# A change to a kernel

A Trainium2 kernel in raw Bass. Each change is traced through the code before it is run; then its result is given, and at the end why.

## The inputs

From the reference program:

~~~python
kernel_name = 'mk_seq_postln_d1_jaxref_r4_e3fa3f'
~~~

The reference program's inputs, by name, type and shape:

~~~text
L0_attn_x: float32 [4, 1024, 256]
L0_attn_w_wave: float32 [256, 24]
L0_attn_b_wave: float32 [24]
L0_attn_w_query: float32 [256, 128]
L0_attn_b_query: float32 [128]
L0_attn_key_weight: float32 [16]
L0_attn_w_se1: float32 [256, 64]
L0_attn_b_se1: float32 [64]
L0_attn_w_se2: float32 [64, 256]
L0_attn_b_se2: float32 [256]
L0_attn_w_out: float32 [256, 256]
L0_ffn_ln1_w: float32 [256]
L0_ffn_ln1_b: float32 [256]
L0_ffn_w_qkv: float32 [256, 768]
L0_ffn_w_proj: float32 [256, 256]
L0_ffn_ln2_w: float32 [256]
L0_ffn_ln2_b: float32 [256]
L0_ffn_gate_w: float32 [256, 8]
L0_ffn_gate_b: float32 [8]
L0_ffn_w1: float32 [8, 256, 1024]
L0_ffn_w2: float32 [8, 1024, 256]
~~~

## The kernel

This version passes the check below. Parts that the changes do not touch are left out, as marked.

~~~python
import concourse.bass as bass
from concourse import mybir
from contextlib import ExitStack
F32 = mybir.dt.float32
BF16 = mybir.dt.bfloat16
I32 = mybir.dt.int32
U16 = mybir.dt.uint16
ALU = mybir.AluOpType
ACT = mybir.ActivationFunctionType
AX = mybir.AxisListType
P = 128
B, L, C = 4, 1024, 256
TOKENS = B * L
TILES = TOKENS // P
BT = L // P
KC = C // P
WH, POS, REACH = 8, 16, 16
WINDOWS = 17 * P + 4 * 2 * 16
WD = C // WH
STEPS = 2 * REACH + 1
NW = 3 * WH + WH * POS
SE = C // 4
H, DK = 16, 16
E, HID = 8, 1024
MT = TILES + E - 1
REGION = TOKENS + P
ROW = 2 * C + 4
EPS = 1e-5
class Chain:
    def __init__(self, eng, sem, base=0):
        self.eng, self.sem, self.base, self.n = eng, sem, base, 0
# ... lines 32 to 40 left out
def build(nc, io, dr):
    with ExitStack() as top:
        sems = {}
        def sem(name):
            assert name not in sems
            sems[name] = top.enter_context(nc.semaphore(name))
            return sems[name]
        def sb(ctx, name, shape, dt=F32):
            return ctx.enter_context(nc.sbuf_tensor(name, shape, dt))
        def ps(ctx, name, shape, dt=F32):
            return ctx.enter_context(nc.psum_tensor(name, shape, dt))
        ident = sb(top, "ident", [P, P])
        identb = sb(top, "identb", [P, P], BF16)
# ... lines 54 to 59 stand in the diff
            par["alpha"] = sb(wave, "par_alpha", [P, TILES, WH])
            par["beta"] = sb(wave, "par_beta", [P, TILES, WH])
            weights = sb(wave, "ws_A", [P, WH // 2, WINDOWS])
# ... lines 63 to 69 stand in the diff
        w_in = sem("experts_in")
        first_in = sb(top, "first_y", [P, 4, C]), sb(top, "first_y0", [P, 4, C])
        first_loaded = sem("pg_y_in"), [sem(f"pg_y0_in{i}") for i in range(2)]
        yn, y_out = [sb(top, f"at_yn{i}", [P, 8, 2, 2 * DK]) for i in range(2)], [sem(f"at_y_out{i}") for i in range(2)]
# ... lines 74 to 80 stand in the diff
        expert, at = sb(top, "expert", [1, MT], I32), sb(top, "tile_row", [1, MT], I32)
        row, row_in = [sb(top, f"ex_row{i}", [P, ROW]) for i in range(8)], [sem(f"ex_row_in{i}") for i in range(8)]
# ... lines 83 to 89 stand in the diff
    zeroed, made = sem("ident_zeroed"), sem("ident_made")
    with nc.Block() as block:
        @block.gpsimd
        def _(pool):
            nc.gpsimd.memset(ident[:], 0.0).then_inc(zeroed, 1)
            pool.wait_ge(zeroed, 1)
            nc.gpsimd.affine_select(out=ident[:], in_=ident[:], compare_op=ALU.not_equal, fill=1.0, base=0,
# ... lines 97 to 101 left out
class Grid:
    NK = REACH + 1
    FAR = 100
    def __init__(self, sb, weights):
        words = weights[:].rearrange("p h n -> p (h n)")
        self.steps = sb("grid_steps", [P, STEPS])
        self.ks = sb("grid_ks", [P, self.NK], BF16)
        self.far = sb("grid_far", [P, self.NK], BF16)
        self.spread = words[:, 0:1024].rearrange("p (n k) -> p n k", k=REACH)
        self.tanhs = words[:, 1024:1792].rearrange("p (t n h) -> p t n h", n=3, h=WH)
        self.qk = words[:, 1792:2048].rearrange("p (t h) -> p t h", h=WH)
def project_waves(nc, sem, sb, ps, io, ident, lpos, grid):
    xb = [sb(f"pw_x{i}", [P, BT, C]) for i in range(2)]
# ... lines 115 to 117 left out
    bias = sb("pw_bias", [P, NW])
# ... lines 119 to 123 left out
    w_in, x_in = sem("wave_w_in"), [sem(f"wave_x_in{i}") for i in range(2)]
    turned, evac, mm = sem("wave_x_turned"), sem("wave_xT_ready"), sem("wave_projected")
    made = sem("grid_made")
    biased, silued, tanhed, qprod, qkd = (sem("wave_" + n) for n in ("biased", "silued", "tanhed", "qk_products", "qk_summed"))
# ... lines 128 to 130 left out
    def row(a, n):
        return a.rearrange("(o n) -> o n", o=1).to_broadcast([P, n])
    with nc.Block() as block:
# ... lines 134 to 159 left out
        def _(a):
# ... lines 161 to 171 left out
            for b in range(B):
# ... lines 173 to 180 left out
                at = tanhs[:, b * BT:(b + 1) * BT, :, :]
# ... lines 182 to 185 left out
        def _(pe):
# ... lines 187 to 196 left out
            for b in range(B):
# ... lines 198 to 207 left out
                last.then_inc(mm, 1)
        @block.vector
        def _(dve):
            def evacuate(b):
                dve.wait_ge(turned, b + 1)
                if b >= 2:
                    dve.wait_ge(mm, b - 1)
                nc.vector.tensor_copy(xT[b % 2][:, 0, :], pT[:, 0, :]).then_inc(evac, 1)
            evacuate(0)
            dve.wait_ge(w_in, 5 * 16)
            for b in range(B):
                if b + 1 < B:
                    evacuate(b + 1)
                dve.wait_ge(mm, b + 1)
                if b:
                    dve.wait_ge(silued, b)
                nc.vector.tensor_tensor(pre[:].rearrange("p (s t) n -> p s t n", t=2), pW3,
                                        bias[:].unsqueeze(1).unsqueeze(1).to_broadcast([P, BT // 2, 2, NW]),
                                        ALU.add).then_inc(biased, 1)
                dve.wait_ge(silued, b + 1)
                nc.vector.tensor_tensor(prod[:].rearrange("p t (h d) -> p (t h) d", h=WH),
                                        act[:, :, 3 * WH:NW].rearrange("p t (h d) -> p t h d", h=WH),
                                        kw[:].unsqueeze(1).to_broadcast([P, BT * WH, POS]).rearrange("p (t h) d -> p t h d", h=WH),
                                        ALU.mult).then_inc(qprod, 1)
                dve.wait_ge(qprod, b + 1)
# ... lines 233 to 239 stand in the diff
    G = 4
    QUAD = WH // 2
# ... lines 242 to 247 left out
    WTOT = sum(width[0])
    assert WTOT == sum(width[1]) == WINDOWS
    slots = [[(j, r) for j in range(BT) for r in range(G) if j in near(g, r)] for g in range(2)]
    NS = len(slots[0])
# ... lines 252 to 254 left out
    NCH = 3
    UCH = NCH * (1 + WH)
    WMAX = max(map(max, width))
    RING = 3
    KSTEPS, KSTEP0 = 3, 6
    FULL0, FREE0, READY0, MM0, OUT0, ROUNDED0 = 2 * UCH, RING, WH * G, 2, 2, 2
    XLOADS = 16 * (1 + 2 * WH)
    assert UCH % RING == 0
    def chunk(h, c):
        n = NS + (G if h is None or h % QUAD == QUAD - 1 else 0)
        return range(n * c // NCH, n * (c + 1) // NCH)
    def home(h, s):
# ... lines 267 to 292 stand in the diff
        GL = LANES // GROUPS
        hold = [t[:].rearrange("p s l -> p (s l)") for t in AT]
# ... lines 295 to 306 left out
        slope, top = (am[:, :, w, :].rearrange("p g (h t) -> p g h t", t=TILES) for w in range(2))
# ... lines 308 to 326 left out
        with nc.Block() as block, nc.allow_non_contiguous_dma(reason="per-channel vectors"):
            @block.sync
            def _(sp):
                def load_x(b):
                    if b >= 2:
                        sp.wait_ge(mm, MM0 + (b - 1) * 4)
                    sp.dma_start(xb[b % 2][:], x[b]).then_inc(x_in[b % 2], 16)
                    for h in range(WH):
                        p = h % QUAD * 2 * EDGE
                        of_head = x[b, :, :, h * WD:(h + 1) * WD]
                        sp.dma_start(xe[b % 2][p:p + EDGE, NEAR + 1:BT, h, :], of_head[P - EDGE:P, 0:BT - NEAR - 1, :]).then_inc(x_in[b % 2], 16)
                        sp.dma_start(xe[b % 2][p + EDGE:p + 2 * EDGE, 0:BT - NEAR - 1, h, :], of_head[0:EDGE, NEAR + 1:BT, :]).then_inc(x_in[b % 2], 16)
# ... lines 339 to 344 stand in the diff
                for dst, src in later:
                    sp.dma_start(dst, src).then_inc(later_in, 16)
                store(0, 0)
                for i in range(B - 1):
                    store(i * 2, 1)
                    store(i * 2 + 1, 0)
                    store(i * 2 + 1, 1)
                    if i + 2 < B:
# ... lines 353 to 362 stand in the diff
                nc.gpsimd.iota(rows[:, EDGE:EDGE + L], pattern=[[1, L]], base=0, channel_multiplier=0,
                               allow_small_or_imprecise_dtypes=True).then_inc(rows_made, 1)
                nc.gpsimd.memset(rows[:, 0:EDGE], OUTSIDE).then_inc(rows_made, 1)
                nc.gpsimd.memset(rows[:, EDGE + L:2 * EDGE + L], OUTSIDE).then_inc(rows_made, 1)
                for e in xe:
# ... lines 368 to 371 left out
                def unit(n, g):
                    pool.wait_ge(full, FULL0 + (n - 1) * UCH + NCH)
                    for r in range(G):
                        pool.wait_ge(kstep, KSTEP0 + (n * G + r + 1) * KSTEPS)
                        nc.gpsimd.tensor_tensor(HE[:, r, :, :, :], edges(HB[:], [0, QUAD], g, r), none, ALU.add).then_inc(hit_edge, 1)
                    for q in range(2):
                        pool.wait_ge(full, FULL0 + (n - 1) * UCH + NCH * (1 + QUAD * (q + 1)))
                        for r in range(G):
                            pool.wait_ge(ready, READY0 + (n * WH + QUAD * q + QUAD - 1) * G + r + 1)
                            nc.gpsimd.tensor_tensor(AE[q][:, r, :, :, :], edges(A[:], [WTOT, QUAD], g, r), none, ALU.add).then_inc(edge, 1)
# ... lines 382 to 387 left out
            def _(a):
                a.sem_inc(ready, READY0)
                a.sem_inc(acc_out, OUT0)
                def locate(n, g, r):
                    t = slice(n * G + r, n * G + r + 1)
                    a.wait_ge(rounded, n * G + r + 1)
                    nc.scalar.activation(raw[r % 2][:, 0:width[g][r]], mrows(g, r), ACT.Identity,
                                         bias=par["mid"][:, t], scale=par["invf"][:, t]).then_inc(raw_ready, 1)
                def place(n, g, r):
                    w, t = width[g][r], slice(n * G + r, n * G + r + 1)
                    a.wait_ge(rounded, ROUNDED0 + n * G + r + 1)
                    nc.scalar.activation(pos[r % 2][:, 0:w], step[r % 2][:, 0:w], ACT.Identity,
                                         bias=par["lpos"][:, t], scale=par["freq"][:, t]).then_inc(placed, 1)
                def exps(n, g, h):
# ... lines 402 to 404 left out
                    for r in range(G):
# ... lines 406 to 408 left out
                        nc.scalar.activation(A[:, h % QUAD, cols(g, r)], KB[g][:, cols(g, r)], ACT.Exp,
                                             bias=par["beta"][:, t, h], scale=par["alpha"][:, t, h]).then_inc(ready, 1)
# ... lines 411 to 436 left out
                nc.scalar.activation(P_[:, :, 0].rearrange("p (g n) -> p g n", g=GROUPS), am[:, :, 1, :], ACT.Exp, scale=-1.0).then_inc(powers, 1)
                a.wait_ge(ranges, SPACED)
                nc.scalar.activation(env, reach, ACT.Exp, scale=-1.0).then_inc(powers, 1)
# ... lines 440 to 456 left out
                for i in range(B - 1):
                    unit(i * 2 + 1, 1, False, False)
# ... lines 459 to 464 stand in the diff
                v = nc.vector
                dve.sem_inc(free, FREE0)
# ... lines 467 to 469 left out
                def steps(n, g, r, link):
                    w, k = width[g][r], n * G + r
                    t, u = slice(n * G + r, n * G + r + 1), r % 2
                    if link == 0:
                        dve.wait_ge(raw_ready, k + 1)
                        v.tensor_scalar(step[u][:, 0:w], raw[u][:, 0:w], MAGIC, MAGIC, ALU.add, ALU.subtract).then_inc(whole, 1)
# ... lines 476 to 482 left out
                    elif link == LATER:
                        dve.wait_ge(placed, k + 1)
                        v.scalar_tensor_tensor(out=pos[u][:, 0:w], in0=pos[u][:, 0:w], scalar=par["phase"][:, t],
                                               in1=mrows(g, r), op0=ALU.add, op1=ALU.subtract).then_inc(kstep, 1)
                    elif link == LATER + 1:
                        dve.wait_ge(kstep, KSTEP0 + k * KSTEPS + 1)
                        dve.wait_ge(full, FULL0 + (n - 1) * UCH + NCH)
# ... lines 490 to 571 left out
                v.tensor_tensor(top, top, m2, ALU.max).then_inc(ranges, 1)
                v.tensor_tensor(reach, over(gain, NK), along(grid.ks), ALU.mult).then_inc(ranges, 1)
# ... lines 574 to 583 left out
                v.tensor_tensor(lanes(par["alpha"][:]), slope, heads(gain), ALU.subtract)
                dve.wait_ge(powers, LOGGED)
                v.scalar_tensor_tensor(out=lanes(par["beta"][:]), in0=top, scalar=-1.0, in1=lnD,
                                       op0=ALU.mult, op1=ALU.subtract).then_inc(ranges, 1)
                unit(0, 0, True, False)
                for i in range(B - 1):
# ... lines 590 to 595 stand in the diff
                pe.sem_inc(mm, MM0)
                def turn(n, g, h, c):
                    if c == 0 and h is None:
                        pe.wait_ge(kstep, KSTEP0 + (n + 1) * G * KSTEPS)
                    elif c == 0:
                        pe.wait_ge(ready, READY0 + (n * WH + h + 1) * G)
                    q = (c if h is None else NCH * (1 + h) + c)
                    pe.wait_ge(free, n * UCH + q + 1)
# ... lines 604 to 609 left out
                    for s in m:
                        to = slice((s - m[0]) * P, (s - m[0] + 1) * P)
                        if s < NS:
                            j, r = slots[g][s]
                            at = off[g][r] + EDGE + (j - near(g, r)[0]) * P
# ... lines 615 to 623 left out
                def products(n, g, hq, i):
                    at = n // 2 % 2
                    order = [j for j in range(BT) if any(jj == j for jj, _ in slots[g])]
                    if i == 0:
                        pe.wait_ge(free, FREE0 + n * UCH + NCH * (1 + QUAD * (hq + 1)))
                        pe.wait_ge(acc_out, OUT0 + (n - 1) * 2 + hq + 1)
                        for r in range(G):
                            for h4 in range(QUAD):
                                nc.tensor.matmul(acc[hq][h4 * WD:(h4 + 1) * WD, r * P:(r + 1) * P],
                                                 xe[at][:, G * g + r, QUAD * hq + h4, :],
                                                 AT[hq][:, home(QUAD - 1, NS + r), :], start=(r == 0), stop=False)
                        return
                    j = order[i - 1]
                    rs = [r for jj, r in slots[g] if jj == j]
                    s = slots[g].index((j, rs[0]))
                    for h4 in range(QUAD):
                        h = QUAD * hq + h4
                        last = nc.tensor.matmul(acc[hq][h4 * WD:(h4 + 1) * WD, rs[0] * P:(rs[-1] + 1) * P],
                                                xb[at][:, j, h * WD:(h + 1) * WD],
                                                AT[hq][:, home(h, s):home(h, s) + len(rs), :],
                                                start=False, stop=(i == len(order)))
                    if i == len(order):
                        last.then_inc(mm, 1)
                NJ = 1 + G + NEAR
                AT0, AT1 = (18, 19, 21, 22, 24, 25, 26), (5, 7, 8, 10, 11, 13, 14)
                assert NCH * 5 + RING <= AT0[0] and RING <= AT1[0] and len(AT0) == len(AT1) == NJ
                def unit(n, g, first, last):
                    for q in range(UCH):
# ... lines 652 to 654 left out
                        if q in AT0:
                            if q == AT0[0] and g == 0:
                                pe.wait_ge(x_in[n // 2 % 2], XLOADS * (n // 4 + 1))
# ... lines 658 to 672 left out
                for j in range(GROUPS):
                    pe.wait_ge(ranges, weighed(j))
                    for k in range(NK):
                        last = nc.tensor.matmul(acc[1][:, j * GL:(j + 1) * GL], ident[:], X[:, k, j * GL:(j + 1) * GL],
# ... lines 677 to 679 left out
                unit(0, 0, True, False)
                for i in range(B - 1):
# ... lines 682 to 689 stand in the diff
    FULL = ROWS + 3
    RING = 4
# ... lines 692 to 698 left out
def attention_buffers(sem, sb):
# ... lines 700 to 709 left out
    a.one_rows, a.red, a.mxmm, a.topped, a.topT, a.split, a.rows_in = (sem("at_" + n) for n in (
        "ones", "reduced", "maxima", "top", "topT", "top_split", "top_rows"))
    return a
def gate_weights(sb, io):
    wse1, wse2, wout = sb("gp_wse1", [P, KC, SE]), sb("gp_wse2", [2 * SE, KC, P]), sb("gp_wout", [P, KC, C])
    wqkv, bse1, bse2 = sb("gp_wqkv", [P, KC, 3 * C]), sb("gp_bse1", [2 * SE, 1]), sb("gp_bse2", [P, KC])
    ln_w, ln_b = sb("gp_lnw", [P, KC]), sb("gp_lnb", [P, KC])
    loads = [(wse1[:], io["L0_attn_w_se1"].rearrange("(k p) n -> p k n", p=P)),
             (wse2[0:SE], io["L0_attn_w_se2"].rearrange("s (k p) -> s k p", p=P)),
             (wse2[SE:], io["L0_attn_w_se2"].rearrange("s (k p) -> s k p", p=P)),
             (wout[:], io["L0_attn_w_out"].rearrange("(k p) n -> p k n", p=P)),
             (wqkv[:], io["L0_ffn_w_qkv"].rearrange("(k p) n -> p k n", p=P)),
             (bse1[0:SE], io["L0_attn_b_se1"].rearrange("(s o) -> s o", o=1)),
             (bse1[SE:], io["L0_attn_b_se1"].rearrange("(s o) -> s o", o=1)),
             (bse2[:], io["L0_attn_b_se2"].rearrange("(k p) -> p k", p=P)),
# ... lines 725 to 741 stand in the diff
    seen, warm = sb("gp_seen", [P, 1]), sb("gp_warm", [P, 1])
    ve, rs, vn, rs2 = (sb("gp_" + n, [P, T]) for n in ("ve", "rs", "vn", "rs2"))
    zT = sb("gp_zT", [P, KC, N])
    rest = [sb(f"gp_rest{i}", [P, N]) for i in range(4)]
    split = [sb(f"gp_split{i}", [P, 3, N], BF16) for i in range(4)]
    vb = sb("gp_v", [P, T, H, 2 * DK])
    pA, pO, pM = ps("gp_pA", [P, KC, N]), ps("gp_pO", [P, T, C]), ps("gp_pM", [P, N])
    p1, pE = pA[:, 0, 0:HALF], pO[:].rearrange("p (h k) c -> p h k c", k=KC)
    negT = pM[0:att.PIECES, 0:P]
    LATE = [pM[:], pO[:, 0:2, :].rearrange("p t c -> p (t c)"), pO[:, 2:4, :].rearrange("p t c -> p (t c)")]
# ... lines 752 to 759 stand in the diff
    y_out, v_out, s_out = att.y0_out, att.v_out, att.split_out
    INV = 6
    oT_d = dr["outT"].rearrange("(k p) n -> p k n", p=P)
    x_d = io["L0_attn_x"].rearrange("b l c -> (b l) c")
    WAITS = 16 * (len(weights) + 2)
    def tokens(d, i):
        return d[bass.ds(i * N, N), :].rearrange("(t p) c -> p t c", p=P)
    def ahead(eng, chunk):
        chunk(0, None, True)
        chunk(1, 0, True)
        for i in range(2, CHUNKS - 1):
            chunk(i, i - 1, True)
        chunk(CHUNKS - 1, CHUNKS - 2, False)
    with nc.Block() as block, nc.allow_non_contiguous_dma(reason="per-channel vectors"):
# ... lines 774 to 785 stand in the diff
                sp.dma_start(dst.rearrange("s (k p) n -> k p s n", p=P)[q % 2, :, :, bass.ds(c * N, N)],
                             split[q][:]).then_inc(s_out[q], 16)
            def store_v(c):
                sp.wait_ge(vd, c * 2 + 2)
                sp.dma_start(tokens(dr["v"], c), vb[:].rearrange("p t h d -> p t (h d)")).then_inc(v_out, 16)
            def load_scores(u):
# ... lines 792 to 797 left out
                for n, (pq, pk) in enumerate(att.STACK):
                    rows = slice(n * DK, (n + 1) * DK)
                    sp.dma_start(att.qst[u][rows, :, :], part(dr["qs"], pq)).then_inc(att.ld[u], 16)
                    sp.dma_start(att.kst[u][rows, :, :], part(dr["ks"], pk)).then_inc(att.ld[u], 16)
                sp.dma_start(att.vst[u][:].rearrange("p t h d -> p t (h d)"),
                             dr["v"][0:L, u * (4 * DK):(u + 1) * (4 * DK)].rearrange("(t p) n -> p t n", p=P)).then_inc(att.v_in[u], 16)
            def chunk(i, prev):
# ... lines 805 to 811 left out
                if i + 2 < CHUNKS:
                    load_sums(i + 2)
                sp.wait_ge(y0d, i * T + T)
                sp.dma_start(tokens(dr["y0"], i), y0[:]).then_inc(y_out, 16)
# ... lines 816 to 825 stand in the diff
                chunk(i, i - 1)
            sp.wait_ge(att.split, att.TOPS)
            for n in range(3):
                sp.dma_start(att.qst[0][att.ROWS + n:att.ROWS + n + 1, :, :].rearrange("o h (t n) -> o (h t) n", t=BT),
                             att.top3[0][:, n, :]).then_inc(att.rows_in, 16)
            for q in range(4):
                store_split(CHUNKS - 1, q)
# ... lines 833 to 844 stand in the diff
                for k in range(KC):
                    a.wait_ge(se2, i * EXCITES + EXCITES)
                    nc.scalar.activation(th[:, k, :].rearrange("p (h n) -> p h n", h=2), pE[:, :, k, :], ACT.Tanh, bias=hb2[:, k:k + 1], scale=0.5).then_inc(tanhed, 1)
            def output(i):
                a.wait_ge(outed, i + 1)
                a.wait_ge(added, i)
                nc.scalar.activation(so[:], pO[:], ACT.Silu, scale=0.5).then_inc(silu3, 1)
            def z(i):
                a.wait_ge(turned, i + 1)
                for k in range(KC):
                    nc.scalar.activation(zT[:, k, :], pA[:, k, :], ACT.Identity, bias=ln_b[:, k:k + 1],
                                         scale=ln_w[:, k:k + 1]).then_inc(zd, 1)
            def top(c, q):
                a.wait_ge(part, c * PARTS + q + 1)
                a.wait_ge(s_out[q], c * 16)
                a.activation(split[q][:, 0, :], pQ[q % 3][:], ACT.Copy, scale=DK ** -0.5 if q < 2 else 1.0).then_inc(hi, 1)
                a.wait_ge(left, c * 4 + q + 1)
                a.activation(split[q][:, 1, :], rest[q][:], ACT.Copy).then_inc(midd, 1)
            def values(c, q):
                a.wait_ge(part, c * PARTS + q + 1)
                a.wait_ge(v_out, c * 16)
                a.copy(vb[:, 2 * (q - 4):2 * (q - 4) + 2, :, 0:DK],
                       pQ[q % 3][:].rearrange("p (t h d) -> p t h d", t=2, h=H)).then_inc(vd, 1)
            def chunk(i, prev, more):
                output(i)
                if prev is not None:
                    top(prev, 0)
                if more:
                    gate_in(i + 1)
                if prev is not None:
                    top(prev, 1)
                    top(prev, 2)
                if more:
                    gate_out(i + 1)
                if prev is not None:
                    top(prev, 3)
# ... lines 881 to 888 stand in the diff
            for q in range(4, 6):
                values(CHUNKS - 1, q)
            nc.scalar.activation(warm[:], hb2[:, 0:1], ACT.Exp)
# ... lines 892 to 899 stand in the diff
                    dve.wait_ge(lo, (c - 1) * 4 + q + 1)
                v.scalar_tensor_tensor(out=rest[q][:], in0=pQ[q % 3][:], scalar=DK ** -0.5 if q < 2 else 1.0,
# ... lines 902 to 904 left out
                v.tensor_tensor(split[q][:, 2, :], rest[q][:], split[q][:, 1, :], ALU.subtract).then_inc(lo, 1)
            def gate_sums(i):
# ... lines 907 to 913 stand in the diff
                w, m = n // att.MAXIMA, n % att.MAXIMA
                dve.wait_ge(att.mxmm, n + 1)
# ... lines 916 to 929 left out
                v.tensor_tensor(t[:, 2, :], att.tail[:], t[:, 1, :], ALU.subtract).then_inc(att.split, 1)
            def chunk(i, prev, more):
# ... lines 932 to 938 stand in the diff
                dve.wait_ge(stats, i * T + T)
                v.tensor_copy(seen[:], st[:, T - 1, 0:1]).then_inc(waited, 1)
                for t in range(T):
# ... lines 942 to 949 left out
                if i:
                    dve.wait_ge(y_out, i * 16)
# ... lines 952 to 956 left out
                for t in range(T):
                    dve.wait_ge(y0d, i * T + t + 1)
# ... lines 959 to 964 left out
                if more:
                    gate_sums(i + 1)
                peaks(i, 6, 7)
                if prev is not None:
                    remain(prev, 3)
# ... lines 970 to 976 stand in the diff
            split_tops()
            peak(att.MAXIMA)
            peak(att.MAXIMA + 1)
            for q in range(4):
                remain(CHUNKS - 1, q)
# ... lines 982 to 984 left out
            low(CHUNKS - 1, 3)
# ... lines 986 to 988 left out
        def _(pool):
            g = nc.gpsimd
            g.memset(eps[:], EPS).then_inc(ones, 1)
            g.memset(power[:], -0.5).then_inc(ones, 1)
            g.memset(vb[:, :, :, DK:2 * DK], 1.0).then_inc(ones, 1)
            pool.wait_ge(ones, 3)
            for k in att.kst:
                g.memset(k[att.ROWS:att.FULL, :, :], 1.0).then_inc(att.one_rows, 1)
            pool.wait_ge(att.one_rows, att.RING)
            def chunk(i):
                c = Chain(pool, inv, i * INV)
                pool.wait_ge(aggred, i * T + T)
                pool.wait_ge(n1d, i * T)
# ... lines 1002 to 1010 left out
        def _(pe):
            pe.wait_ge(w_in, WAITS)
            def parts(c, q):
# ... lines 1014 to 1023 left out
                else:
                    for t in range(2):
                        for k in range(KC):
                            tile = 2 * (q - 4) + t
                            last = nc.tensor.matmul(pQ[q % 3][:, t * C:(t + 1) * C], zT[:, k, tile * P:(tile + 1) * P],
# ... lines 1029 to 1035 stand in the diff
                    pe.wait_ge(zd, (i - 1) * KC)
                for k in range(KC):
                    for h in range(2):
                        last = nc.tensor.matmul(pA[h * SE:(h + 1) * SE, 0, 0:HALF], wse1[:, k, :],
                                                oT[:, bass.ds(i % 2, 1), k, h * HALF:(h + 1) * HALF], start=(k == 0), stop=(k == KC - 1))
                last.then_inc(se1, 1)
            def excite(i):
                pe.wait_ge(silu1, i + 1)
                if i:
                    pe.wait_ge(silu3, i)
                for k in range(KC):
                    for h in range(2):
                        nc.tensor.matmul(pE[:, h, k, :], wse2[h * SE:(h + 1) * SE, k, :],
                                         s1[h * SE:(h + 1) * SE, :], start=True, stop=True).then_inc(se2, 1)
            def peak(n):
# ... lines 1051 to 1054 left out
                if w:
                    pe.wait_ge(silu3, CHUNKS)
# ... lines 1057 to 1067 left out
            def chunk(i, prev, more):
# ... lines 1069 to 1077 left out
                last.then_inc(outed, 1)
# ... lines 1079 to 1095 left out
                pe.wait_ge(silu1, i + 2 if more else i + 1)
                for t in range(T):
                    pe.wait_ge(n1d, i * T + t + 1)
# ... lines 1099 to 1106 stand in the diff
            nc.tensor.transpose(negT, att.top_[:], ident[:]).then_inc(att.topT, 1)
# ... lines 1108 to 1110 left out
            for q in range(PARTS):
                parts(CHUNKS - 1, q)
# ... lines 1113 to 1115 left out
def attention(nc, sem, sb, ps, io, dr, ident, w2, w_in, later, later_in, first_in, first_loaded, yn, y_out, att):
    UNITS = B * H // 2
    STACK, ROWS, FULL, RING, LOADS = att.STACK, att.ROWS, att.FULL, att.RING, att.LOADS
    PIECES, MAXIMA, TOPS, TURN, PER = att.PIECES, att.MAXIMA, att.TOPS, att.TURN, att.PER
    HALF = L // 2
    CHUNKS = TOKENS // HALF
# ... lines 1122 to 1126 left out
    topped, topT, split, rows_in = att.topped, att.topT, att.split, att.rows_in
# ... lines 1128 to 1134 left out
    oed, oT, yd, rd = (sem("at_" + n) for n in ("acc_out", "outT", "y", "rden"))
    negT = pm[0:PIECES, 0:2, :, :].rearrange("p t h d -> p (t h d)")
    with nc.Block() as block, nc.allow_non_contiguous_dma(reason="per-channel vectors"):
# ... lines 1138 to 1287 left out
        def _(pe):
# ... lines 1289 to 1311 left out
            def values(w, u, s):
# ... lines 1313 to 1315 left out
                for p in range(2):
                    for h in range(2):
                        at = (2 * p + h) * 2 * DK
# ... lines 1319 to 1355 left out
def projection_weights(sb, io):
    wp, gw, gb = sb("pg_wproj", [P, KC, C]), sb("pg_gw", [P, KC, E]), sb("pg_gb", [P, E])
    ln_w, ln_b = sb("pg_lnw", [P, KC]), sb("pg_lnb", [P, KC])
    loads = [(wp[:], io["L0_ffn_w_proj"].rearrange("(k p) n -> p k n", p=P)),
             (gw[:], io["L0_ffn_gate_w"].rearrange("(k p) n -> p k n", p=P)),
             (gb[:], io["L0_ffn_gate_b"].rearrange("(o n) -> o n", o=1).to_broadcast([P, E])),
# ... lines 1362 to 1368 stand in the diff
    T = max(SIZES)
    N = T * P
    INV = 2
    wp, gw, gb, ln_w, ln_b = weights
    yc = first_in[0]
    y0 = [first_in[1], sb("pg_y0", [P, T, C])]
    yT, zT = sb("pg_yT", [P, KC, N]), sb("pg_zT", [P, KC, N])
    RING = 4
# ... lines 1377 to 1379 left out
    hot, lower, ones = sb("pg_hot", [P, T, E], BF16), sb("pg_lower", [P, P], BF16), sb("pg_ones", [P, P], BF16)
    back, next_, region = sb("pg_back", [P, E]), sb("pg_next", [P, E]), sb("pg_region", [P, E])
    place, mine, slotf = sb("pg_place", [P, T, E]), sb("pg_mine", [P, T, E]), sb("pg_slotf", [P, T])
    slot = sb("pg_slot", [P, TILES], I32)
    padrow, pad = sb("pg_padrow", [P, ROW]), sb("pg_pad", [1, E], I32)
    tiles, start, hop = sb("pg_tiles", [1, E]), sb("pg_start", [1, E]), sb("pg_hop", [1, E])
# ... lines 1386 to 1392 stand in the diff
    pC = ps("pg_pC", [P, T + 1, E])
    summed, numbered, hotd, counted, placed, padded, route, table = (sem("pg_" + n) for n in (
# ... lines 1395 to 1398 left out
    consts = sem("pg_consts")
    y_in, y0_in = first_loaded
    turned, yTd, outed, added, stats, waited, aggred, rooted, inv, n2d, nT, zd, gated = (sem("pg_" + n) for n in (
        "turned", "yT", "projected", "added", "stats", "waited", "aggr", "root", "rstd", "n2", "n2T", "zT", "gate"))
    ROUTE, PLACES, CONSTS, TABLE = 5, 4, 13, 14
    WAITS = 16 * len(weights)
    def tokens(d, i):
        return d[FIRST[i] * P:FIRST[i + 1] * P, :].rearrange("(t p) c -> p t c", p=P)
# ... lines 1407 to 1411 left out
    with nc.Block() as block, nc.allow_non_contiguous_dma(reason="per-channel vectors"):
        @block.sync
        def _(sp):
# ... lines 1415 to 1425 left out
            for e in range(0, E, 2):
                row = sp.value_load(pad[0:1, e:e + 1], min_val=0, max_val=E * REGION - P)
# ... lines 1428 to 1431 left out
            row = sp.value_load(at[0:1, 0:1], min_val=0, max_val=E * REGION - P)
# ... lines 1433 to 1484 left out
        def _(a):
# ... lines 1486 to 1491 left out
            def scale(i):
# ... lines 1493 to 1495 left out
                for k in range(KC):
                    a.activation(zT[:, k, 0:SIZES[i] * P], pN[:, k, 0:SIZES[i] * P], ACT.Identity, bias=ln_b[:, k:k + 1],
                                 scale=ln_w[:, k:k + 1]).then_inc(zd, 1)
# ... lines 1499 to 1504 left out
            def normalise(i):
# ... lines 1506 to 1509 left out
                for t in range(SIZES[i]):
                    a.activation(rows[i % RING][:, t, 0:C], x2[i % 2][:, t, :], ACT.Identity, bias=shift[:, t:t + 1],
                                 scale=rs[:, t:t + 1]).then_inc(n2d, 1)
# ... lines 1513 to 1696 left out
    turned, zd, up, gelu, down, added = (sem("ex_" + n) for n in ("turned", "zT", "up", "gelu", "down", "added"))
    first_turned, consts, stats, waited, aggred, inv, outd = (sem("ex_" + n) for n in ("first_turned", "consts", "stats", "waited", "aggr", "rstd", "out"))
# ... lines 1699 to 1825 left out
SCRATCH = {
# ... lines 1827 to 1838 left out
def kernel(**inputs):
# ... lines 1840 to 1843 left out
    arrays, io = {}, {}
    for name in _INS:
        a = _np.ascontiguousarray(inputs[name])
        arrays[f"in_{name}"] = a
        io[name] = nc.dram_tensor(f"in_{name}", list(a.shape), mybir.dt.from_np(a.dtype), kind="ExternalInput").ap()
    io["out"] = nc.dram_tensor("out_0", [B, L, C], F32, kind="ExternalOutput").ap()
    dr = {n: nc.dram_tensor(f"scratch_{n}", shape, dt, kind="Internal").ap() for n, (shape, dt) in SCRATCH.items()}
# ... lines 1851 to 1853 left out
~~~

## The check

Each version is built for the chip and then run in the instruction-level simulator with its race detector on. The run must end, and the outputs must be finite and agree with the reference within bounds. A version can fail by a data race, a semaphore race, a deadlock, NaN or inf, wrong values, a read of memory that it has not written, or a refusal by the build. The simulator fills memory that was never written with NaN and refuses most reads of bytes that still belong to an earlier tile. The race detector takes semaphore waits and drains, with what follows from them, as order. Queue order serves between TensorE's matmuls and transposes, except in the row-tile case below; on another engine it does not order a compute instruction's write after an earlier compute instruction's read, whatever the distance. It also counts as data races, when nothing orders them, two engines on one PSUM bank and 32-partition quadrant, reads included; two matmuls from different row tiles of one tiling mode into one bank and quadrant; and two Pool instructions in which different Q7 cores both read or both write the same 16 partitions, the cores being counted from each operand's start partition. A wait on an engine's compute instruction covers its earlier compute instructions. Most reads of SBUF or PSUM bytes last written under another tensor's name are refused, padding included.

## Change 1, to the kernel above

~~~diff
--- before.py
+++ after.py
@@ -54,6 +54,7 @@
         constants(nc, sem, ident, identb)
         gates, gate_loads = gate_weights(lambda *a: sb(top, *a), io)
         gates_in = sem("gate_weights_in")
+        opening = Opening(sem, lambda *a: sb(top, *a))
         with ExitStack() as wave:
             par = {n: sb(wave, "par_" + n, [P, TILES]) for n in ("freq", "phase", "invf", "mid", "kmin", "kmax")}
             par["lpos"] = sb(wave, "par_lpos", [P, TILES])
@@ -63,7 +64,7 @@
             grid = Grid(lambda *a: sb(wave, *a), weights)
             with ExitStack() as ctx:
                 project_waves(nc, sem, lambda *a: sb(ctx, *a), lambda *a: ps(ctx, *a), io, ident, par["lpos"], grid)
-            wave_sampling(nc, sem, sb, ps, io, dr, ident, identb, par, weights, grid, gate_loads, gates_in)
+            wave_sampling(nc, sem, sb, ps, io, dr, ident, identb, par, weights, grid, gates, gate_loads, gates_in, opening)
         projs, proj_loads = projection_weights(lambda *a: sb(top, *a), io)
         projs_in = sem("projection_weights_in")
         w2 = sb(top, "w2", [P, HID // P, E, C])
@@ -74,7 +75,7 @@
         with ExitStack() as both:
             att = attention_buffers(sem, lambda *a: sb(both, *a))
             with ExitStack() as ctx:
-                gate_and_project(nc, sem, lambda *a: sb(ctx, *a), lambda *a: ps(ctx, *a), io, dr, ident, gates, gates_in, att)
+                gate_and_project(nc, sem, lambda *a: sb(ctx, *a), lambda *a: ps(ctx, *a), io, dr, ident, gates, gates_in, opening, att)
             with ExitStack() as ctx:
                 attention(nc, sem, lambda *a: sb(ctx, *a), lambda *a: ps(ctx, *a), io, dr, ident, w2, w_in, proj_loads, projs_in,
                           first_in, first_loaded, yn, y_out, att)
@@ -83,7 +84,7 @@
         w1, w1_in = [sb(top, f"ex_w1{i}", [P, KC, HID]) for i in range(3)], [sem(f"ex_w1_in{i}") for i in range(3)]
         with ExitStack() as ctx:
             project_and_route(nc, sem, lambda *a: sb(ctx, *a), lambda *a: ps(ctx, *a), io, dr, ident, projs, projs_in, expert, at, first_in, first_loaded,
-                              [(s, 32 * (B * H // 2 // 4)) for s in y_out], row, row_in, w1, w1_in)
+                              [(s, 32 * (B * H // 2 // 4)) for s in y_out], row, row_in, w1, w1_in, opening.residuals)
         with ExitStack() as ctx:
             experts(nc, sem, lambda *a: sb(ctx, *a), lambda *a: ps(ctx, *a), io, dr, ident, w2, projs, expert, at, row, row_in, w1, w1_in)
 def constants(nc, sem, ident, identb):
@@ -233,7 +234,7 @@
                 nc.vector.reduce_sum(qk[:, b * BT:(b + 1) * BT, :], prod[:].rearrange("p t (h d) -> p t h d", h=WH),
                                      AX.X).then_inc(qkd, 1)
             dve.wait_ge(qkd, B)
-def wave_sampling(nc, sem, sb, ps, io, dr, ident, identb, par, A, grid, later, later_in):
+def wave_sampling(nc, sem, sb, ps, io, dr, ident, identb, par, A, grid, gates, later, later_in, opening):
     MAGIC = 1.5 * 2.0 ** 23
     NEAR, EDGE = 2, 16
     OUTSIDE = -1.0e6
@@ -267,26 +268,27 @@
         return h % QUAD * NS + s
     with ExitStack() as ctx:
         AT = [sb(ctx, f"ws_AT{q}", [P, HEADS, P]) for q in range(2)]
-        KB = [sb(ctx, f"ws_steps{g}", [P, WTOT], BF16) for g in range(2)]
+        KB = [opening.steps, sb(ctx, "ws_steps", [P, WTOT], BF16)]
         HB = sb(ctx, "ws_hit", [P, WTOT], BF16)
-        HT = [sb(ctx, f"ws_hitT{g}", [P, NS + G, P], BF16) for g in range(2)]
+        HT = [opening.hits, sb(ctx, "ws_hitT", [P, NS + G, P], BF16)]
         AE = [sb(ctx, f"ws_AE{q}", [P, G, QUAD, 2, EDGE]) for q in range(2)]
         HE = sb(ctx, "ws_hitE", [P, G, QUAD, 2, EDGE], BF16)
         raw, pos = ([sb(ctx, f"ws_{n}{i}", [P, WMAX]) for i in range(2)] for n in ("raw", "pos"))
         step, size = ([sb(ctx, f"ws_{n}{i}", [P, WMAX], BF16) for i in range(2)] for n in ("step", "size"))
-        xb = [sb(ctx, f"ws_x{i}", [P, BT, C]) for i in range(2)]
-        xe = [sb(ctx, f"ws_xe{i}", [P, BT, WH, WD]) for i in range(2)]
+        xb = [opening.x, sb(ctx, "ws_x", [P, BT, C])]
+        xe = [opening.xe, sb(ctx, "ws_xe", [P, BT, WH, WD])]
         zero = sb(ctx, "ws_zero", [P, 1])
         rows = sb(ctx, "ws_rows", [P, L + 2 * EDGE])
         ot = [sb(ctx, f"ws_ot{i}", [P, G * P]) for i in range(2)]
         pA = [ps(ctx, f"ws_pA{i}", [P, 8 * P]) for i in range(RING)]
         acc = [ps(ctx, f"ws_acc{i}", [P, G * P]) for i in range(2)]
+        squeezed, excited = pA[0][:, 0:opening.HALF], pA[1][:].rearrange("p (h k n) -> p h k n", h=2, k=KC)
         rows_made, xe_zero = sem("ws_rows_made"), sem("ws_xe_zero")
         x_in = [sem(f"ws_x_in{i}") for i in range(2)]
         hit_edge, edge = sem("ws_hit_edge"), sem("ws_exp_edge")
         raw_ready, whole, rounded, placed, sized, kstep = (sem("ws_" + n) for n in ("raw", "whole", "rounded", "placed", "sized", "kgen"))
         ready, full, free, mm, acc_out = (sem("ws_" + n) for n in ("exp", "chunk_full", "chunk_free", "products", "acc_out"))
-        ot_out = [sem(f"ws_ot_out{i}") for i in range(2)]
+        ot_out = opening.out_stored
         x = io["L0_attn_x"].rearrange("b (t p) c -> b p t c", p=P)
         outT = dr["outT"].rearrange("(q p) n -> q p n", p=P)
         NK, LANES, GROUPS = Grid.NK, WH * TILES, 4
@@ -339,6 +341,14 @@
                 def store(n, hq):
                     sp.wait_ge(acc_out, OUT0 + n * 2 + hq + 1)
                     sp.dma_start(outT[hq, :, n * (G * P):(n + 1) * (G * P)], ot[hq][:]).then_inc(ot_out[hq], 16)
+                def open_gate():
+                    sp.wait_ge(mm, MM0 + (2 * B - 2) * 2)
+                    for hq in range(2):
+                        sp.wait_ge(ot_out[hq], 16 * 2)
+                    for i in range(2):
+                        sp.dma_start(opening.oT[:, i, :, :], dr["outT"].rearrange("(k p) n -> p k n", p=P)[:, :, i * (G * P):(i + 1) * (G * P)]).then_inc(opening.o_in[i], 16)
+                    sp.wait_ge(ready, READY0 + (2 * B - 1) * (WH * G))
+                    sp.dma_start(opening.xc, io["L0_attn_x"].rearrange("b l c -> (b l) c")[0:G * P, :].rearrange("(t p) c -> p t c", p=P)).then_inc(opening.x_in, 16)
                 sp.wait_ge(xe_zero, 3)
                 load_x(0)
                 load_x(1)
@@ -353,10 +363,9 @@
                         load_x(i + 2)
                     store(i * 2 + 2, 0)
                 store(2 * B - 2, 1)
+                open_gate()
                 store(2 * B - 1, 0)
                 store(2 * B - 1, 1)
-                for hq in range(2):
-                    sp.wait_ge(ot_out[hq], 16 * 2 * B)
                 sp.wait_ge(later_in, 16 * len(later))
             @block.gpsimd
             def _(pool):
@@ -459,6 +468,14 @@
                     unit(i * 2 + 2, 0, False, False)
                 unit(2 * B - 1, 1, False, True)
                 drain(2 * B - 1, 0)
+                a.wait_ge(later_in, 16 * len(later))
+                a.wait_ge(opening.se1, 1)
+                nc.scalar.activation(opening.s1, squeezed, ACT.Silu, bias=gates[4][:, 0:1]).then_inc(opening.silu1, 1)
+                a.wait_ge(opening.half, 1)
+                a.wait_ge(opening.se2, opening.EXCITES)
+                for k in range(KC):
+                    nc.scalar.activation(opening.th[:, k, :].rearrange("p (h n) -> p h n", h=2), excited[:, :, k, :], ACT.Tanh,
+                                         bias=opening.hb2[:, k:k + 1], scale=0.5).then_inc(opening.tanhed, 1)
                 drain(2 * B - 1, 1)
             @block.vector
             def _(dve):
@@ -590,6 +607,12 @@
                     unit(i * 2 + 1, 1, False, False)
                     unit(i * 2 + 2, 0, False, False)
                 unit(2 * B - 1, 1, False, True)
+                dve.wait_ge(later_in, 16 * len(later))
+                v.tensor_scalar(opening.hb2[:], gates[5][:], 0.5, None, ALU.mult).then_inc(opening.half, 1)
+                dve.wait_ge(opening.tanhed, KC)
+                dve.wait_ge(opening.o_in[0], 16)
+                v.scalar_tensor_tensor(out=opening.gated, in0=opening.th, scalar=1.0, in1=opening.oT[:, 0, :, :],
+                                       op0=ALU.add, op1=ALU.mult).then_inc(opening.gate, 1)
             @block.tensor
             def _(pe):
                 pe.sem_inc(full, FULL0)
@@ -682,8 +705,41 @@
                     unit(i * 2 + 1, 1, False, False)
                     unit(i * 2 + 2, 0, False, False)
                 unit(2 * B - 1, 1, False, True)
-                for i in range(NJ):
+                pe.wait_ge(later_in, 16 * len(later))
+                pe.wait_ge(opening.o_in[0], 16)
+                pe.wait_ge(free, 2 * B * UCH + 1)
+                for k in range(KC):
+                    for h in range(2):
+                        last = nc.tensor.matmul(squeezed[h * SE:(h + 1) * SE, :], gates[0][:, k, :],
+                                                opening.oT[:, 0, k, h * opening.HALF:(h + 1) * opening.HALF], start=(k == 0), stop=(k == KC - 1))
+                last.then_inc(opening.se1, 1)
+                for i in range(2):
                     products(2 * B - 1, 1, 1, i)
+                pe.wait_ge(opening.silu1, 1)
+                pe.wait_ge(free, 2 * B * UCH + 2)
+                for k in range(KC):
+                    for h in range(2):
+                        nc.tensor.matmul(excited[:, h, k, :], gates[1][h * SE:(h + 1) * SE, k, :], opening.s1[h * SE:(h + 1) * SE, :],
+                                         start=True, stop=True).then_inc(opening.se2, 1)
+                for i in range(2, NJ):
+                    products(2 * B - 1, 1, 1, i)
+class Opening:
+    T = 4
+    N = T * P
+    HALF = N // 2
+    EXCITES = 2 * KC
+    def __init__(self, sem, sb):
+        x, xe, steps, hits = sb("lent_x", [P, 2048]), sb("lent_xe", [P, 2048]), sb("lent_steps", [P, WINDOWS // 2]), sb("lent_hits", [P, 21 * P // 2])
+        self.x, self.xe = x[:].rearrange("p (t c) -> p t c", t=BT), xe[:].rearrange("p (t h d) -> p t h d", t=BT, h=WH)
+        self.steps, self.hits = steps[:].bitcast(BF16), hits[:].bitcast(BF16).rearrange("p (s l) -> p s l", l=P)
+        self.oT = x[:].rearrange("p (o k n) -> p o k n", o=2, k=KC)
+        self.th, self.gated = (xe[:, i * KC * self.N:(i + 1) * KC * self.N].rearrange("p (k n) -> p k n", k=KC) for i in range(2))
+        self.xc, self.s1 = steps[:, 0:self.T * C].rearrange("p (t c) -> p t c", c=C), hits[:, 0:self.HALF]
+        self.residuals = [x[:, i * self.T * C:(i + 1) * self.T * C].rearrange("p (t c) -> p t c", c=C) for i in range(2)]
+        self.hb2 = sb("gp_hb2", [P, KC])
+        self.o_in, self.x_in, self.half = [sem(f"gp_o_in{i}") for i in range(2)], sem("gp_x_in"), sem("gp_half_bias")
+        self.se1, self.silu1, self.se2, self.tanhed, self.gate = (sem("gp_" + n) for n in ("se1", "silu1", "se2", "tanh", "gated"))
+        self.out_stored = [sem(f"ws_ot_out{i}") for i in range(2)]
 class Scores:
     STACK = [(0, 0), (0, 1), (1, 0), (1, 1), (0, 2), (2, 0)]
     ROWS = DK * len(STACK)
@@ -725,17 +781,12 @@
              (ln_w[:], io["L0_ffn_ln1_w"].rearrange("(k p) -> p k", p=P)),
              (ln_b[:], io["L0_ffn_ln1_b"].rearrange("(k p) -> p k", p=P))]
     return (wse1, wse2, wout, wqkv, bse1, bse2, ln_w, ln_b), loads
-def gate_and_project(nc, sem, sb, ps, io, dr, ident, weights, w_in, att):
-    T = 4
-    N = T * P
-    HALF = N // 2
-    EXCITES = 2 * KC
+def gate_and_project(nc, sem, sb, ps, io, dr, ident, weights, w_in, opening, att):
+    T, N, HALF, EXCITES = opening.T, opening.N, opening.HALF, opening.EXCITES
     CHUNKS = TOKENS // N
     PARTS = 6
     wse1, wse2, wout, wqkv, bse1, bse2, ln_w, ln_b = weights
-    hb2 = sb("gp_hb2", [P, KC])
-    oT, xc = sb("gp_oT", [P, 2, KC, N]), sb("gp_x", [P, T, C])
-    s1, th, gated = sb("gp_s1", [P, HALF]), sb("gp_th", [P, KC, N]), sb("gp_gated", [P, KC, N])
+    hb2, oT, xc, s1, th, gated = opening.hb2, opening.oT, opening.xc, opening.s1, opening.th, opening.gated
     so, res, y0, n1 = sb("gp_so", [P, T, C]), sb("gp_res", [P, T, C]), sb("gp_y0", [P, T, C]), sb("gp_n1", [P, T, C])
     st, mv = sb("gp_st", [P, T, 6]), sb("gp_mv", [P, T, 2])
     eps, power = sb("gp_eps", [P, T]), sb("gp_power", [P, T])
@@ -752,8 +803,9 @@
     AHEAD = 2
     FIRST = CHUNKS - att.MAXIMA // 8
     pQ = [ps(f"gp_pQ{i}", [P, N]) for i in range(3)]
-    o_in, x_in, ones, half = (sem("gp_" + n) for n in ("o_in", "x_in", "consts", "half_bias"))
-    se1, silu1, se2, tanhed, gate, outed, silu3 = (sem("gp_" + n) for n in ("se1", "silu1", "se2", "tanh", "gated", "wout", "silu3"))
+    o_in, x_in = opening.o_in, opening.x_in
+    se1, silu1, se2, tanhed, gate = opening.se1, opening.silu1, opening.se2, opening.tanhed, opening.gate
+    ones, outed, silu3 = (sem("gp_" + n) for n in ("consts", "wout", "silu3"))
     added, stats, aggred, inv, y0d, n1d, turned, zd = (sem("gp_" + n) for n in ("added", "stats", "aggr", "rstd", "y0", "n1", "turned", "z"))
     part, hi, left, midd, lo, vd = (sem("gp_" + n) for n in ("part", "hi", "rest", "mid", "lo", "v"))
     waited = sem("gp_waited")
@@ -774,12 +826,13 @@
         @block.sync
         def _(sp):
             def load_sums(i):
-                if i >= 2:
-                    sp.wait_ge(se1, i)
-                sp.dma_start(oT[:, bass.ds(i % 2, 1), :, :].rearrange("p o k n -> p (o k) n"), oT_d[:, :, bass.ds(i * N, N)]).then_inc(o_in, 16)
+                sp.wait_ge(se1, i)
+                for stored in opening.out_stored:
+                    sp.wait_ge(stored, 16 * (i + 1))
+                sp.dma_start(oT[:, bass.ds(i % 2, 1), :, :].rearrange("p o k n -> p (o k) n"), oT_d[:, :, bass.ds(i * N, N)]).then_inc(o_in[i % 2], 16)
             def load_x(i):
                 sp.wait_ge(added, i)
-                sp.dma_start(xc[:], tokens(x_d, i)).then_inc(x_in, 16)
+                sp.dma_start(xc, tokens(x_d, i)).then_inc(x_in, 16)
             def store_split(c, q):
                 sp.wait_ge(lo, c * 4 + q + 1)
                 dst = dr["qs"] if q < 2 else dr["ks"]
@@ -816,10 +869,6 @@
                 if prev is not None:
                     store_split(prev, 3)
                     store_v(prev)
-            load_sums(0)
-            load_x(0)
-            sp.wait_ge(se1, 1)
-            load_sums(1)
             chunk(0, None)
             chunk(1, 0)
             for i in range(2, CHUNKS):
@@ -833,12 +882,11 @@
             store_v(CHUNKS - 1)
         @block.scalar
         def _(a):
-            a.wait_ge(half, 1)
             def gate_in(i):
                 a.wait_ge(se1, i + 1)
                 if i:
                     a.wait_ge(se2, i * EXCITES)
-                nc.scalar.activation(s1[:], p1, ACT.Silu, bias=bse1[:, 0:1]).then_inc(silu1, 1)
+                nc.scalar.activation(s1, p1, ACT.Silu, bias=bse1[:, 0:1]).then_inc(silu1, 1)
             def gate_out(i):
                 if i:
                     a.wait_ge(gate, i)
@@ -881,8 +929,6 @@
                     values(prev, 4)
                     values(prev, 5)
                 z(i)
-            gate_in(0)
-            gate_out(0)
             ahead(a, chunk)
             for q in range(4):
                 top(CHUNKS - 1, q)
@@ -892,8 +938,6 @@
         @block.vector
         def _(dve):
             v = nc.vector
-            dve.wait_ge(w_in, WAITS)
-            v.tensor_scalar(hb2[:], bse2[:], 0.5, None, ALU.mult).then_inc(half, 1)
             def remain(c, q):
                 dve.wait_ge(hi, c * 4 + q + 1)
                 if c:
@@ -907,7 +951,7 @@
                 dve.wait_ge(tanhed, i * KC + KC)
                 if i:
                     dve.wait_ge(outed, i)
-                v.scalar_tensor_tensor(out=gated[:], in0=th[:], scalar=1.0,
+                v.scalar_tensor_tensor(out=gated, in0=th, scalar=1.0,
                                        in1=oT[:, bass.ds(i % 2, 1), :, :].rearrange("p o k n -> p (o k) n"), op0=ALU.add,
                                        op1=ALU.mult).then_inc(gate, 1)
             def peak(n):
@@ -932,7 +976,7 @@
                 peaks(i, 0, 2)
                 dve.wait_ge(silu3, i + 1)
                 dve.wait_ge(x_in, i * 16 + 16)
-                v.tensor_tensor(res[:], so[:], xc[:], ALU.add).then_inc(added, 1)
+                v.tensor_tensor(res[:], so[:], xc, ALU.add).then_inc(added, 1)
                 dve.wait_ge(added, i + 1)
                 for t in range(T):
                     v.bn_stats(st[:, t, :], res[:, t, :]).then_inc(stats, 1)
@@ -970,7 +1014,6 @@
                     low(prev, 2)
                     low(prev, 3)
                 peaks(i, 7, 8)
-            gate_sums(0)
             ahead(dve, chunk)
             dve.wait_ge(att.red, att.MAXIMA)
             v.tensor_tensor(att.top_[:], att.mx[0][:, :, 0], att.mx[0][:, :, 1], ALU.max).then_inc(att.topped, 1)
@@ -1029,7 +1072,7 @@
                                                     wqkv[:, k, 2 * C:3 * C], start=(k == 0), stop=(k == KC - 1))
                 last.then_inc(part, 1)
             def squeeze(i):
-                pe.wait_ge(o_in, i * 16 + 16)
+                pe.wait_ge(o_in[i % 2], i // 2 * 16 + 16)
                 if i:
                     pe.wait_ge(silu1, i)
                 if i >= 2:
@@ -1099,8 +1142,6 @@
                     for k in range(KC):
                         last = nc.tensor.transpose(pA[:, k, t * P:(t + 1) * P], n1[:, t, k * P:(k + 1) * P], ident[:])
                 last.then_inc(turned, 1)
-            squeeze(0)
-            excite(0)
             ahead(pe, chunk)
             pe.wait_ge(att.topped, 1)
             pe.wait_ge(att.red, att.MAXIMA)
@@ -1362,7 +1403,7 @@
              (ln_w[:], io["L0_ffn_ln2_w"].rearrange("(k p) -> p k", p=P)),
              (ln_b[:], io["L0_ffn_ln2_b"].rearrange("(k p) -> p k", p=P))]
     return (wp, gw, gb, ln_w, ln_b), loads
-def project_and_route(nc, sem, sb, ps, io, dr, ident, weights, w_in, expert, at, first_in, first_loaded, y_out, first_rows, rows_in, w1, w1_in):
+def project_and_route(nc, sem, sb, ps, io, dr, ident, weights, w_in, expert, at, first_in, first_loaded, y_out, first_rows, rows_in, w1, w1_in, x2):
     SIZES = [4] * (TILES // 4 - 1) + [2, 2]
     FIRST = [sum(SIZES[:i]) for i in range(len(SIZES) + 1)]
     CHUNKS = len(SIZES)
@@ -1386,7 +1427,6 @@
     below, earlier = sb("pg_below", [1, E, E]), sb("pg_earlier", [1, E, E])
     js, begun, hops = sb("pg_js", [1, MT]), sb("pg_begun", [1, MT, E]), sb("pg_hops", [1, MT, E])
     exf, atf, js128 = (sb("pg_" + n, [1, MT]) for n in ("exf", "atf", "js128"))
-    x2 = [sb(f"pg_x2{i}", [P, T, C]) for i in range(2)]
     st, mv, seen = sb("pg_st", [P, T, 6]), sb("pg_mv", [P, T, 2]), sb("pg_seen", [P, 1])
     eps, root, rs, shift = sb("pg_eps", [P, 1]), *(sb("pg_" + n, [P, T]) for n in ("root", "rs", "shift"))
     pY, pO, pN, pG = ps("pg_pY", [P, KC, N]), ps("pg_pO", [P, T, C]), ps("pg_pN", [P, KC, N]), ps("pg_pG", [P, T, E])
~~~

### Trace

1. Hunks in order.
 - Top level: `Opening` tensors and semaphores are allocated in `top`, before the `wave` stack, and passed on.
 - `wave_sampling`: `KB[0]`, `HT[0]`, `xb[0]`, `xe[0]` become views of `lent_*`. `squeezed` and `excited` alias `pA[0]` and `pA[1]`. `ot_out` moves to `opening`.
 - SP: `open_gate` is added and the final waits on `ot_out` are removed.
 - ACT, DVE, PE: the first gate (squeeze, silu, excite, tanh, gating) moves in.
 - `gate_and_project`: the prologue for chunk 0 is removed, `o_in` is split by parity, and `load_sums` waits on `out_stored`.
 - `project_and_route`: `x2` becomes views of `lent_x`.

2. Shapes. `x` is 2048 words: 8·256 as xb, 2·2·512 as oT, 2·1024 as residuals. `xe` is 8·8·32 = 2048; `th` takes 0:1024 and `gated` 1024:2048. WINDOWS = 17·128 + 128 = 2304, so 1152 words give 2304 bf16, and xc needs 1024 of them. Near counts 3+4+5+5 give NS = 17, so hits hold 21·128 bf16 in 1344 words. Each view stays in one named tensor, so no name changes under a read.

3. Is lent_x free when `open_gate` loads oT? `sp.wait_ge(mm, MM0 + (2 * B - 2) * 2)` is 14, which means units 0 to 5, the last to use `xb[0]` (b = 2). Unit 6 and 7 use `xb[1]`. `load_x(2)` had landed before PE read it. Closed by that wait.

4. Are outT chunks 0 and 1 in DRAM by then? Each hq needs two stores, and `ot_out[hq]` at 32 is asked. SP has issued `store(6, 1)` by then. The lines of drain are left out, so whether it waits for the previous store cannot be quoted; reuse of `ot[hq]` requires some such wait in the passing kernel. No fault is shown here.

5. xc lands on `KB[0]` after `ready` reaches READY0 + 7·32, all exps of units 0 to 6, and unit 6 is the last with g = 0. The exps follow the DVE steps that they wait on. No fault is shown.

6. PSUM reuse. UCH = 27 and 8 units give 216 chunks. Squeeze waits `free` ≥ 217; with FREE0 = 3 that is 214 evacuations, through chunk 213, and 213 % 3 = 0 is `pA[0]`. Excite waits 218, through chunk 214, which is `pA[1]`. Both are exact. Squeeze halves go to partitions 0–63 and 64–127, hence separate quadrants, so each `start` clears only its own. Excite's h = 0 and h = 1 are different row tiles, but `excited` strides h by 512 words, one bank each. Two k groups in one bank do not accumulate, so the second start is harmless.

7. Is s1 free over `HT[0]`? Its last use is unit 6's evacuations, before chunk 213 in `free`; ACT follows through `se1`. And th over `xe[0]`? Its products ended with unit 5, earlier on PE than `se1`. gated follows `tanhed`.

8. Deadlock? PE after unit 7 needs `later_in`, `o_in[0]`, `free`. SP reaches `open_gate` after `store(6, 1)`, which needs only drain(6,1). ACT does drain(7,0), then waits `se1`, which PE issues without needing drain(7,1). `half` comes from DVE after its unit 7, whose chunks PE has filled. `tanhed` follows `se2`, and PE then finishes products. No cycle.

9. Removed gate prologue. PE still waits `w_in` at 16·10. ACT and DVE lost their waits, yet both now wait `later_in` for the same ten loads in the preceding block. `squeeze(i)` waits `i // 2 * 16 + 16` on its parity: i = 1 gives 16, i = 7 gives 64. `load_sums(7)` waits `out_stored` at 128, so DRAM reads of outT are covered.

10. Removed SP waits: `sp.wait_ge(ot_out[hq], 16 * 2 * B)`. What did they protect besides DRAM? The last stores (7,0) and (7,1) read `ws_ot0` and `ws_ot1`, which the `ctx` stack frees at its end. The remaining line is `sp.wait_ge(later_in, ...)`, unrelated. By the Trainium skill's DMA page, landing is known only from the full semaphore count, so these reads are still open when the next phase starts.

11. Does the next phase write those bytes early? Offsets are from the start of `wave`, assuming addresses are handed out in stack order.
 - Wave: 768+128+1024+1024+36864 plus about 290 of grid ≈ 40,100.
 - Sampling up to ot: AT 2·36,864 (72 heads, from `home(QUAD - 1, NS + r)`, whose largest index is 71), KB 4608, HB 4608, HT 5376, AE 4096, HE 1024, raw and pos 10,752, step and size 5376, x 8192, xe 8192, zero, rows 4224 ≈ 130,200. So ot lies at about 170,300 to 174,400.
 - Gate phase: projs 2200, w2 65,536, first_in 8192, yn 4096 ≈ 80,030. qst, kst, vst, taken as four slots each at 4096+4096+2048 = 40,960. so, res, y0, n1 16,384, small ones about 200, zT 4096, rest 8192, split 12,288, vb 8192: vb ends at about 170,400 plus the other attention buffers (mx, top_, top3, tail), of unprinted size but at least one to two KiB. vb's tail therefore falls on `ws_ot0`.

12. Who writes vb? `g.memset(vb[:, :, :, DK:2 * DK], 1.0)`, third Pool instruction of the block, with no wait on `out_stored`. Only `load_sums` waits there, on SP, and its 128 comes at i = 7. Nothing orders the memset after the DMA's read of ot.

13. Space. Top before wave is about 10.6 KB plus 26.4 KB of lent tensors, 37,000 bytes; sampling ends near 211,400 of about 212,800. Routing adds to about 211,100 with a few lines unseen. Both are near the limit, but no overflow follows from printed lines. Experts' buffers are mostly left out.

14. Weighing. Views, PSUM counts and the handshakes hold. The exposed place is the dropped completion wait on the last two stores while their source is released; the layout, in part estimated, puts vb on it. A race detector working on order should report the memset against the store's read. Forecast: a data race; residual doubt lies in the unprinted sizes.

Verdict before the run: it fails with a data race (chance of passing: 30 in 100).

### Result

The version read memory that it had not written, or went out of bounds.

~~~text
RuntimeError: Attempt to read data for sbuf tensor ws_ot1 (id: 65) accessed memory that's potentially conflicting with
  - gp_v (line 49, 
~~~

## Trying a fix

Steps 10 to 12 found it: the store still reading `ws_ot1` (id 65) meets `gp_v`, the `vb` of step 12; the text breaks off after "line 49,". The cut waits return: a wait before the Pool memset alone, it seems, would leave other new owners of either `ot` unordered.

~~~diff
--- before.py
+++ after.py
@@ -367,4 +367,6 @@
                 store(2 * B - 1, 0)
                 store(2 * B - 1, 1)
+                for hq in range(2):
+                    sp.wait_ge(ot_out[hq], 16 * 2 * B)
                 sp.wait_ge(later_in, 16 * len(later))
             @block.gpsimd
~~~

Eight stores per half raise each `ot_out` to 128, so the sampling block cannot end while a store reads `ot`, and every later owner of those bytes follows. SP has issued all stores by then, so no deadlock comes of it, and no space is added. The moved gate stays. The remaining risk is a second fault that the early stop hid, in left-out readers of the lent buffers or in semaphore order; it looks small. Chance of passing: 85 in 100.

The patched version passed the check.

The run confirms that the restored waits close the fault; the patched version was not run on a chip. They add more order than needed: the whole next block now waits for the last stores, an overlap the change had opened. The gate stays moved. The try's "would leave other new owners of either `ot` unordered" is a guess: the printed lines fix no owner besides `vb`, whose other writer, the copy in `values`, would need the order too; whether a wait on Pool would reach that copy rests on left-out lines. Owners in blocks after the gate block were ordered already, since SP waits for both `out_stored` at 128 in `load_sums(7)` before that block ends.

## Why change 1 failed

The rule is the check's own: most reads of SBUF or PSUM bytes last written under another tensor's name are refused. Before the change, `sp.wait_ge(ot_out[hq], 16 * 2 * B)` kept the block open until both sources had been read.

A chip would be exposed too: the Trainium skill's DMA page says that only the full semaphore count shows a DMA has finished, so the store could send the memset's ones to `outT`. Not run on a chip.

The trace in hindsight. Steps 10 and 12 found the cause. Step 14 went wrong in naming the failure: it said "A race detector working on order should report the memset against the store's read", though the check also refuses most reads of SBUF or PSUM bytes last written under another tensor's name, and recycled stack memory is that case. The memset stands early in its block while the last store has only just been issued, so a store that reads after the memset was the likely order, and the refusal would come first.

Step 11 put the tail of `vb` on `ws_ot0`; the message names `ws_ot1`, directly after it. The step's sum was an estimate, with `mx`, `top_` and `tail` unsized, so the printed code does not fix how far `vb` reaches. At 8 KiB `vb` can cover both tensors, and the store from `ws_ot0`, issued earlier, may have finished first, so the message does not show that `ws_ot0` was clear of it. Step 12 also passed over ACT's copies into `vb` in `values`; in the patched version the end of the sampling block orders them after both stores. Step 2's "xc needs 1024 of them" holds only for the 1152 words: `self.xc` slices `steps`, whose elements are four-byte words, so it covers 2048 of the 2304 bf16 places.

To carry over. When a change drops a final wait on DMA stores, list every first writer of the freed source bytes in the code that follows, and see that the stores' full count is ordered before each. Where those bytes carry a new tensor's name, expect this check to refuse the late read.
